# Twelve graph-network update steps and two graph layers over 3125 nodes

A Trainium2 kernel in raw Bass, and a series of changes to it. Each change is traced through the code, then its result is given.

For each batch of twelve five-node windows, DVE builds one-hot tables, PE multiplies them into PSUM banks 0 to 2 or 3 to 5, and ACT's `evict` stores 60 columns of the fp16 matrix `adj`. Between these batches the node rows are transposed, multiplied by `w_in` and passed through Tanh into `state`, which is split into the fp16 pair `hi` and `lo`. Each of the twelve steps multiplies `hi` and `lo` by `adj`, scales the sums, runs a Gelu layer and a Tanh layer, and updates `state`; two graph layers follow. A degree total that differs from `EDGES` raises `flag` and sends the engines into a fallback branch that rebuilds the sums. Explicit semaphores order everything, and several of them start with one free increment, `OPEN`.

## The inputs

The reference program's inputs, by name, type and shape:

~~~text
x: float32 [3125, 128]
src: int32 [53125]
dst: int32 [53125]
L0_gnn_W_in: float32 [128, 128]
L0_gnn_b_in: float32 [128]
L0_gnn_W1: float32 [128, 256]
L0_gnn_b1: float32 [256]
L0_gnn_W2: float32 [256, 128]
L0_gnn_b2: float32 [128]
L0_gnn_clearance: float32 [1]
L1_gnn_W1: float32 [128, 128]
L1_gnn_b1: float32 [128]
L1_gnn_W2: float32 [128, 128]
L1_gnn_b2: float32 [128]
~~~

## The kernel

This version passes the check below. Parts that the changes do not touch are left out, as marked.

~~~python
from contextlib import ExitStack
import concourse.bass as bass
from concourse import mybir
F32 = mybir.dt.float32
F16 = mybir.dt.float16
I32 = mybir.dt.int32
BF16 = mybir.dt.bfloat16
ALU = mybir.AluOpType
ACT = mybir.ActivationFunctionType
AX = mybir.AxisListType
NODES = 3125
P = 128
FULL = NODES // P
LAST = NODES - FULL * P
TILES = FULL + 1
SHORT = TILES - 1
STACK = 64
EDGES = 53125
FEAT = 128
HID = 256
STEPS = 12
DT = 0.5
EPS = 1e-5
GROUP_TILES = 4
GROUPS = [(0, 4), (4, 4), (8, 4), (12, 4), (16, 4), (21, 4), (20, 1)]
NG = len(GROUPS)
TAIL = NG - 1
SPANS = [(k0 * P, min(nt * P, NODES - k0 * P)) for k0, nt in GROUPS]
K_ORDER = [(k, g) for g, (k0, nt) in enumerate(GROUPS[:TAIL]) for k in range(k0, k0 + nt) if k != SHORT]
K_ORDER += [(SHORT, TAIL - 1), (GROUPS[TAIL][0], TAIL)]
K_FIRST = [e for e in K_ORDER if e[0] != SHORT] + [e for e in K_ORDER if e[0] == SHORT]
FIRST_BANK = [7, 6, 0, 1, 2, 6, 7]
HEAD = 2 * GROUP_TILES
LAST_HEAD = GROUP_TILES
WIN = 5
WINDOWS = NODES // WIN
WQ = 125
WCOLS = WINDOWS // WQ
WROW = TILES * WIN
SLOTS = 128
CHUNK = EDGES // WQ
BANK_WIN = 4
BANKS = 3
BATCH = BANKS * BANK_WIN
BATCHES = WINDOWS // BATCH
RUN = 2
EVERY = 4
TURN_AT = [2 + EVERY * g for g in range(NG)]
PROD_AT = [b + EVERY // 2 for b in TURN_AT]
LO_AT = [b + 4 for b in PROD_AT]
ENTRY_BATCHES = (LO_AT[-1] + 2) // 2 * 2
EARLY_TILES = 2
EARLY = EARLY_TILES * (BATCHES - ENTRY_BATCHES)
EARLY_PARTS = [(0, min(EARLY, FULL)), (0, max(EARLY - FULL, 0))]
PACK = 4096
LANES = 32
BLOCK = NODES // 5
HALVES = [(0, 313), (313, BLOCK - 313)]
SUB = 5
TURNS = CHUNK // SUB
OPEN = 1
SCRATCH = TILES * FEAT + 512 + 128 + 1024 + 256 + 512
SPLIT_TOP = 14
LN_SCALE = 2.0**11
ROW_BOUND = 12.0
def gnn_kernel(nc, x, src, dst, W_in, b_in, W1, b1, W2, b2, clearance, G1, gb1, G2, gb2, out):
    ctx = ExitStack()
    with ctx:
        def sb(name, shape, dt):
            return ctx.enter_context(nc.sbuf_tensor(name, shape, dt))
        def sem(name):
            return ctx.enter_context(nc.semaphore(name))
        rdeg_dram = nc.dram_tensor("rdeg_scratch", (NODES,), F32).ap()
        dinv_dram = nc.dram_tensor("dinv_scratch", (NODES,), F32).ap()
        deg_dram = nc.dram_tensor("deg_scratch", (NODES,), F32).ap()
        packed_dram = nc.dram_tensor("packed_scratch", (EDGES,), I32).ap()
        x2_dram = nc.dram_tensor("x2_scratch", (NODES, FEAT), F32).ap()
        rest_dram = nc.dram_tensor("rest_scratch", (TILES, P, NODES), F16).ap()
# ... lines 79 to 95 left out
        def col(n):
            at[0] += n
            return cols[:, at[0] - n:at[0]]
# ... lines 99 to 181 left out
        o = [0]
        def place(n, like=room):
            o[0] += n
            return like[:, o[0] - n:o[0]]
# ... lines 186 to 202 left out
        tall, talli = adj_flat[:, :].bitcast(F32), adj_flat[:, :].bitcast(I32)
        edge_i = place(WINDOWS, talli)
        lane_i = place(WINDOWS, talli)
        row_i = place(WINDOWS, talli)
        ones16 = place(1, tall).bitcast(F16)
        o[0] += o[0] % 2
        steps16 = place((WIN + 1) * (WINDOWS + 1) // 2, tall).bitcast(F16)[:, 0:(WIN + 1) * WINDOWS].rearrange(
            "p (d q) -> p d q", d=WIN + 1)
        assert o[0] <= TILES * NODES // 2
        ps = ctx.enter_context(nc.psum_tensor("ps", [128, 8, 512], F32))
        ps_agg = [ps[:, 0, :], ps[:, 1, :], ps[:, 2, :]]
        ps_hid = [ps[:, 3, :], ps[:, 4, :]]
        ps_hid_tail = [ps[:, 7, 0:P], ps[:, 7, P:2 * P]]
        ps_out = [ps[:, 5, :], ps[:, 6, :]]
# ... lines 217 to 317 left out
        def rows(t, dram, g):
            k0, nt = GROUPS[g]
            k1 = min(k0 + nt, FULL)
            pairs = [(t[:, k0:k1, :], dram[k0 * P:k1 * P, :].rearrange("(k p) f -> p k f", p=P))]
            if k0 + nt == TILES:
                pairs.append((t[0:LAST, SHORT, :], dram[FULL * P:NODES, :]))
            return pairs
        def parts(g):
            return 2 if sum(GROUPS[g]) == TILES else 1
        def tiles_of(t, g):
            k0, nt = GROUPS[g]
            return t[:, k0:k0 + nt, :].rearrange("p k f -> p (k f)")
        def window_layout(a):
            return a.rearrange("(g q d) -> q g d", g=WCOLS, q=WQ)
# ... lines 332 to 352 left out
            def store_norms(done):
                sp.dma_start(window_layout(rdeg_dram), rdeg[0:WQ, :].rearrange("p (g d) -> p g d", g=WCOLS)
                             ).then_inc(done, 16)
                sp.dma_start(window_layout(dinv_dram), dinv[0:WQ, :].rearrange("p (g d) -> p g d", g=WCOLS)
                             ).then_inc(done, 16)
            def load_norm_columns(done):
                with nc.allow_non_contiguous_dma("a column of one float per node"):
                    sp.dma_start(dinv_col[:, 0:FULL], dinv_dram[0:FULL * P].rearrange("(k p) -> p k", p=P)
                                 ).then_inc(done, 16)
                    sp.dma_start(dinv_col[0:LAST, SHORT:TILES],
                                 dinv_dram[FULL * P:NODES].rearrange("(k p) -> p k", p=LAST)).then_inc(done, 16)
# ... lines 364 to 419 left out
        def _(pool):
            big = dict(allow_small_or_imprecise_dtypes=True)
            nc.gpsimd.memset(e_in_d[:, CHUNK:CHUNK + 1], 1 << 20)
            nc.gpsimd.memset(state[:, SHORT, :], 0.0).then_inc(s_pad, 1)
            nc.gpsimd.iota(thresholds, pattern=[[WIN, WINDOWS]], base=0, channel_multiplier=0, **big)
            nc.gpsimd.iota(chunk_d[:, CHUNK + 1:CHUNK + 2], pattern=[[0, 1]], base=0, channel_multiplier=CHUNK, **big)
            nc.gpsimd.iota(wfirst, pattern=[[WQ * WIN, WCOLS]], base=0, channel_multiplier=WIN, **big).then_inc(s_const, 1)
            nc.gpsimd.memset(ident[:, :], 0.0).then_inc(s_ident, 1)
            pool.wait_ge(s_ident, 1)
            nc.gpsimd.memset(ones16, 1.0)
            nc.gpsimd.memset(ones_col, 1.0)
            nc.gpsimd.affine_select(out=ident[:, :], in_=ident[:, :], compare_op=ALU.not_equal, fill=1.0,
                                    base=0, pattern=[[-1, P]], channel_multiplier=1).then_inc(s_ident, 1)
            nc.gpsimd.memset(lo[:, SHORT, :], 0.0)
            nc.gpsimd.memset(bias_ones, 1.0)
# ... lines 435 to 456 left out
            for g in range(WCOLS):
                pool.wait_ge(s_start, g + 1)
                nc.gpsimd.indirect_dma_start(
                    wedge_i[:, g, :], None, packed_dram.rearrange("(n o) -> n o", o=1),
                    bass.IndirectOffsetOnAxis(ap=start_i[:, g:g + 1], axis=0)).then_inc(s_wedges[g], 16)
            pool.wait_ge(s_ln, 1)
            for g, (k0, nt) in enumerate(GROUPS):
# ... lines 464 to 466 left out
                last.then_inc(s_y, 1)
            pool.wait_ge(s_flag, 1)
            missed = pool.value_load(flag[0:1, 0:1], min_val=0, max_val=1)
            with pool.If(missed != 0):
# ... lines 471 to 473 left out
                def stream_rest(turn, g):
                    c0, n = SPANS[g]
                    with pool.Fori(0, TILES) as k:
                        pool.wait_ge(s_restu, (turn * NG + g) * TILES + k + OPEN)
                        pool.dma_start(rest_tile[:, 0:n],
                                       rest_dram[bass.ds(k, 1), :, c0:c0 + n].rearrange("k p d -> p (k d)")
                                       ).then_inc(s_rest[g], 16)
# ... lines 481 to 484 left out
        def _(pe):
# ... lines 486 to 488 left out
            for g in range(WCOLS):
                nc.tensor.matmul(ps[0:WQ, g, 0:CHUNK + 2], here[:, g * WQ:(g + 1) * WQ], chunk_d, start=True, stop=True
                                 ).then_inc(s_chunk, 1)
            pe.wait_ge(s_ident, 2)
            for g in range(WCOLS):
                pe.wait_ge(s_keys, g + 1)
                nc.tensor.transpose(ps[:, g, 0:WQ], wedge[:, g, :], ident[0:WQ, 0:WQ]).then_inc(s_keysT, 1)
            pe.wait_ge(s_steps, 1)
            for g in range(WCOLS):
                for d in range(WIN + 1):
                    mm = nc.tensor.matmul(ps[0:WQ, 6, g * (WIN + 1) + d:g * (WIN + 1) + d + 1],
                                          steps16[:, d, g * WQ:(g + 1) * WQ], ones16[:, 0:1], start=True, stop=True)
            mm.then_inc(s_counted, 1)
            def degree_total():
                pe.wait_ge(s_deg, 1)
                nc.tensor.matmul(ps[0:1, 6, 64:65], deg_sum[0:WQ, :], ones_col[0:WQ, :], start=True, stop=True
                                 ).then_inc(s_degsum, 1)
            def entry_transpose(g):
                k0, nt = GROUPS[g]
                pe.wait_ge(s_y, g + 1)
                if g == 0:
                    pe.wait_ge(s_flag, 1)
                else:
                    pe.wait_ge(s_yTc, g)
                for i in range(nt):
                    mm = nc.tensor.transpose(ps[:, 6, i * P:(i + 1) * P], state[:, k0 + i, :], ident[:, :])
                mm.then_inc(s_yT, 1)
            def entry_product(g, part):
                k0, nt = GROUPS[g]
                if part == 1:
                    for i in range(nt // 2, nt):
                        mm = nc.tensor.matmul(ps[:, 7, i * FEAT:(i + 1) * FEAT], yT[g % 2][:, i, :], w_in[:, :],
                                              start=False, stop=(i == nt - 1))
                    mm.then_inc(s_e, 1)
                    return
                pe.wait_ge(s_b_in, 64)
                pe.wait_ge(s_terms, 1)
                pe.wait_ge(s_yTc, g + 1)
                if g >= 1:
                    pe.wait_ge(s_upd, g)
                nc.tensor.matmul(ps[:, 7, 0:nt * FEAT], bias_ones,
                                 bias_terms.rearrange("p (o f) -> p o f", o=1).broadcast_to((terms, nt, FEAT)),
                                 start=True, stop=False)
                for i in range(nt // 2):
                    nc.tensor.matmul(ps[:, 7, i * FEAT:(i + 1) * FEAT], yT[g % 2][:, i, :], w_in[:, :],
                                     start=False, stop=False)
            def window(buf, w, bank, place):
                b, i_ = w // RUN, w % RUN
                target = bank[:, 0:BANK_WIN * WROW].rearrange("p (k c) -> p k c", k=TILES)
                return nc.tensor.matmul(target[:, :, place * WIN:(place + 1) * WIN], Lb[buf][:, b, :, i_],
                                        Rb[buf][:, b, :, i_].rearrange("p (k d) -> p k d", d=WIN),
                                        start=True, stop=True)
            def multiply(u, i):
                pe.wait_ge(s_lr[u], i + 1)
                pe.wait_ge(s_ev[u], i + OPEN)
                for w in range(BATCH):
                    mm = window(u, w, ps[:, 3 * u + w // BANK_WIN, :], w % BANK_WIN)
                mm.then_inc(s_mm[u], 1)
            for b in range(ENTRY_BATCHES):
                multiply(b % 2, b // 2)
                if b == 1:
                    degree_total()
                if b in TURN_AT:
                    entry_transpose(TURN_AT.index(b))
                if b in PROD_AT:
                    entry_product(PROD_AT.index(b), 0)
                if b - 1 in PROD_AT:
                    entry_product(PROD_AT.index(b - 1), 1)
            def first_sums(g, part):
                c0, n = SPANS[g]
                for at in range(*part):
                    k = K_FIRST[at][0]
                    for values in (hi, lo):
                        if values is hi or k != SHORT:
                            mm = nc.tensor.matmul(ps[:, FIRST_BANK[g], 0:n], values[:, k, :], adj[:, k, c0:c0 + n],
                                                  start=(at == 0 and values is hi), stop=(k == SHORT))
                return mm
            pe.wait_ge(s_lo, NG)
            for b in range(ENTRY_BATCHES, BATCHES):
                multiply(b % 2, b // 2)
                for place in range((b - ENTRY_BATCHES) * EARLY_TILES, (b - ENTRY_BATCHES + 1) * EARLY_TILES):
                    first_sums(place // FULL, (place % FULL, place % FULL + 1))
            pe.wait_ge(s_last[0], 1)
            pe.wait_ge(s_ev[0], BATCHES // 2 + OPEN)
            window(0, 0, ps[:, 0, :], 0).then_inc(s_last[1], 1)
            missed = pe.value_load(flag[0:1, 0:1], min_val=0, max_val=1)
            with pe.If(missed != 0):
                pe.wait_ge(s_last[2], 1)
                pe.wait_ge(g_conv, 1)
                def tile_sum(j, number, left):
                    first = (j * (TILES + 1) + number) * TURNS
                    pe.wait_ge(g_ready, first + 1)
                    for b, (c0, n) in enumerate(HALVES):
                        nc.tensor.matmul(ps[:, b, 0:n], g_zero, c625[:, c0:c0 + n], start=True, stop=False)
                    with pe.Fori(0, TURNS) as c:
                        pe.wait_ge(g_ready, first + c + 1)
                        for s in range(SUB):
                            for b, (c0, n) in enumerate(HALVES):
                                mm = nc.tensor.matmul(ps[:, b, 0:n], left(s), gR[:, s, c0:c0 + n],
                                                      start=False, stop=False)
                        mm.then_inc(g_done, 1)
                    for b, (c0, n) in enumerate(HALVES):
                        mm = nc.tensor.matmul(ps[:, b, 0:n], g_zero, c625[:, c0:c0 + n], start=False, stop=True)
                    mm.then_inc(g_tile, 1)
                with pe.Fori(0, 5) as j:
                    with pe.Fori(0, TILES) as k:
                        pe.wait_ge(g_kept, j * TILES + k + OPEN)
                        pe.wait_ge(g_degk, j + OPEN)
                        tile_sum(j, k, lambda s: gL[:, s, :])
                    pe.wait_ge(g_kept, j * TILES + TILES + OPEN)
                    tile_sum(j, TILES, lambda s: g_one)
                pe.wait_ge(g_degk, 5 + OPEN)
                for g in range(2):
                    first_sums(g, EARLY_PARTS[g])
                pe.wait_ge(g_apair, 16)
            def add_rest(turn, g, bank, r):
                n = SPANS[g][1]
                pe.wait_ge(s_rest[g], (turn * TILES + r + 1) * 16)
                nc.tensor.matmul(bank, hi[:, bass.ds(r, 1), :].rearrange("p k f -> p (k f)"), rest_tile[:, 0:n],
                                 start=False, stop=False)
                nc.tensor.matmul(bank, lo[:, bass.ds(r, 1), :].rearrange("p k f -> p (k f)"), rest_tile[:, 0:n],
                                 start=False, stop=False).then_inc(s_restu, 1)
            def edge_sums(turn, g, split, first, part=(0, TILES)):
                c0, n = SPANS[g]
                bank = ps_agg[2 if g == TAIL else g % 2][:, 0:n]
                his, los = split
                def product(values, k, is_first, is_last):
                    return nc.tensor.matmul(bank, values[:, k, :], adj[:, k, c0:c0 + n], start=is_first, stop=is_last)
                for at in range(*part):
                    k, owner = K_ORDER[at]
                    if g == 0 and owner == 0:
                        if at == 0:
                            pe.wait_ge(his, first + 1)
                            for i in range(GROUP_TILES):
                                product(hi, K_ORDER[i][0], i == 0, False)
                            pe.wait_ge(los, first + 1)
                            for i in range(GROUP_TILES):
                                mm = product(lo, K_ORDER[i][0], False, False)
                        continue
                    if g == 0:
                        pe.wait_ge(los, first + owner + 1)
                        if k == SHORT:
                            pe.wait_ge(s_pair, 16)
                    if k == K_ORDER[-1][0]:
                        with pe.If(missed != 0):
                            with pe.Fori(0, TILES) as r:
                                add_rest(turn, g, bank, r)
                    product(hi, k, at == 0, False)
                    if k != SHORT:
                        mm = product(lo, k, False, k == K_ORDER[-1][0])
                return mm
            pe.wait_ge(s_last[2], 1)
            pe.wait_ge(s_w, 16 * 8)
            def hidden(t, g):
                n = SPANS[g][1]
                pe.wait_ge(s_aggT, t * NG + g + 1 + OPEN)
                pe.wait_ge(s_gelu, t * 2 * NG + (2 * g if g < TAIL else 0) + OPEN)
                for h in range(2):
                    nc.tensor.matmul(ps_hid_tail[h] if g == TAIL else ps_hid[h][:, 0:n], w1[:, h * FEAT:(h + 1) * FEAT],
                                     agg[g == TAIL][:, 0:n], start=True, stop=True).then_inc(s_hid, 1)
            def outputs(t, g):
                nt = GROUPS[g][1]
                pe.wait_ge(s_gelu, t * 2 * NG + 2 * g + 2 + OPEN)
                pe.wait_ge(s_tanh, t * NG + (g if g < TAIL else 0) + OPEN)
                for i in range(nt):
                    for h in range(2):
                        mm = nc.tensor.matmul(ps_out[g == TAIL][:, i * FEAT:(i + 1) * FEAT],
                                              hid[g == TAIL][:, h, i * P:(i + 1) * P], w2[:, h, :],
                                              start=(h == 0), stop=(h == 1))
                mm.then_inc(s_out, 1)
            def step(t, last):
                for g in range(NG):
                    if g == 0:
                        edge_sums(t, 0, (s_hi, s_lo), t * NG, (HEAD, TILES)).then_inc(s_agg, 1)
                    else:
                        pe.wait_ge(s_aggT, t * NG + g - 1 + OPEN)
                        edge_sums(t, g, (s_hi, s_lo), t * NG).then_inc(s_agg, 1)
                    if g >= 2:
                        outputs(t, g - 2)
# ... lines 668 to 673 left out
                    edge_sums(STEPS, 0, (c_hi[0], c_lo[0]), 0, (0, LAST_HEAD))
                else:
                    edge_sums(t + 1, 0, (s_hi, s_lo), (t + 1) * NG, (0, HEAD))
                outputs(t, TAIL - 1)
                outputs(t, TAIL)
            def first_step():
                if EARLY_PARTS[1][1] < FULL:
                    first_sums(1, (EARLY_PARTS[1][1], FULL))
                for g in range(NG):
                    if g >= 2:
                        first_sums(g, (0, FULL))
                    pe.wait_ge(s_pair, 16)
                    c0, n = SPANS[g]
                    bank = ps[:, FIRST_BANK[g], 0:n]
                    with pe.If(missed != 0):
                        with pe.Fori(0, TILES) as r:
                            add_rest(0, g, bank, r)
                    first_sums(g, (FULL, TILES)).then_inc(s_agg, 1)
                    if g >= 3:
                        outputs(0, g - 3)
                    if g >= 2:
                        hidden(0, g - 2)
                edge_sums(1, 0, (s_hi, s_lo), NG, (0, GROUP_TILES))
                outputs(0, TAIL - 2)
                hidden(0, TAIL - 1)
                hidden(0, TAIL)
                edge_sums(1, 0, (s_hi, s_lo), NG, (GROUP_TILES, HEAD))
                outputs(0, TAIL - 1)
                outputs(0, TAIL)
# ... lines 703 to 706 left out
            for layer in range(2):
                def product(g):
# ... lines 709 to 712 left out
                    for i in range(nt):
                        mm = nc.tensor.matmul(ps_out[g == TAIL][:, i * FEAT:(i + 1) * FEAT],
                                              agg[g == TAIL][:, i * P:(i + 1) * P], wg[:, layer, :],
                                              start=True, stop=True)
                    mm.then_inc(c_out[layer], 1)
                if layer == 0:
                    pe.wait_ge(s_diag, 2)
                    for part in ((0, LAST_HEAD, 12), (1, 0, 12), (0, 12, 20), (1, 12, 20)):
                        edge_sums(STEPS, part[0], (c_hi[0], c_lo[0]), 0, part[1:])
                for g in range(NG):
# ... lines 723 to 726 left out
                    edge_sums(STEPS + layer, g, (c_hi[layer], c_lo[layer]), 0,
                              (20 if layer == 0 and g < 2 else 0, TILES)).then_inc(c_agg[layer], 1)
                    if g >= 1:
                        product(g - 1)
                    if layer == 0 and g == 3:
                        pe.wait_ge(s_sq, 1)
                        nc.tensor.matmul(ps[:, 7, 0:1], ones_all, top[:, 0:1], start=True, stop=True).then_inc(s_sqT, 1)
                product(TAIL)
        @block.scalar
        def _(act):
            def split_hi(group, state_count, factor):
                act.wait_ge(s_upd, state_count)
                nc.scalar.activation(tiles_of(hi, group), tiles_of(state, group), ACT.Copy, scale=factor
                                     ).then_inc(s_hi, 1)
            for done in (*s_ev, s_gelu, s_tanh):
                act.sem_inc(done, OPEN)
            with nc.allow_non_contiguous_dma("one float on every partition"):
                act.dma_start(decay, clearance.rearrange("(a f) -> a f", a=1).broadcast_to((128, 1))).then_inc(s_decay, 16)
            act.dma_start(w_in[:, :], W_in).then_inc(s_b_in, 16)
            act.wait_ge(s_b_room, 1)
            for p in (0, 32, 64):
# ... lines 748 to 758 left out
            def slot_edges(g):
                act.wait_ge(s_keysT, g + 1)
                nc.scalar.activation(edge_i[:, g * WQ:(g + 1) * WQ], ps[:, g, 0:WQ], ACT.Relu).then_inc(s_edge, 1)
            def slot_keys(g):
                act.wait_ge(s_bits, g + 1)
                q = slice(g * WQ, (g + 1) * WQ)
                nc.scalar.activation(key_l[:, q], row_i[:, q], ACT.Copy)
                nc.scalar.activation(key_r[:, q], lane_i[:, q], ACT.Copy).then_inc(s_kc, 1)
            slot_edges(0)
            for g in range(1, WCOLS):
                slot_edges(g)
                slot_keys(g - 1)
            slot_keys(WCOLS - 1)
            act.wait_ge(s_var, 1)
            nc.scalar.activation(ln_a[:, :], ln_b[:, :], ACT.Sqrt).then_inc(s_std, 1)
            def entry_copy(g):
                nt = GROUPS[g][1]
                act.wait_ge(s_yT, g + 1)
                if g >= 2:
                    act.wait_ge(s_e, g - 1)
                nc.scalar.activation(yT[g % 2][:, 0:nt, :], ps[:, 6, 0:nt * P].rearrange("p (k f) -> p k f", f=P),
                                     ACT.Relu).then_inc(s_yTc, 1)
            def entry_tanh(g):
                act.wait_ge(s_e, g + 1)
                nc.scalar.activation(tiles_of(state, g), ps[:, 7, 0:GROUPS[g][1] * FEAT], ACT.Tanh).then_inc(s_upd, 1)
            def evict(u, i):
                act.wait_ge(s_mm[u], i + 1 + OPEN)
                nc.scalar.activation(
                    adj[:, :, bass.ds((i * 2 + u) * BATCH * WIN, BATCH * WIN)].rearrange(
                        "p k (b c) -> p b k c", b=BANKS),
                    ps[:, 3 * u:3 * u + 3, 0:BANK_WIN * WROW].rearrange(
                        "p b (k c) -> p b k c", k=TILES), ACT.Copy).then_inc(s_ev[u], 1)
            for b in range(ENTRY_BATCHES):
                evict(b % 2, b // 2)
                if b == 2:
                    act.wait_ge(s_deg1, 1)
                    nc.scalar.activation(root[0:WQ, :], root[0:WQ, :], ACT.Sqrt).then_inc(s_sqrt, 1)
                if b in TURN_AT:
                    entry_copy(TURN_AT.index(b))
                if b - 1 in PROD_AT:
                    entry_tanh(PROD_AT.index(b - 1))
# ... lines 800 to 808 left out
            act.wait_ge(s_last[2], 1)
            act.dma_start(adj[STACK:P, SHORT, :], adj[0:STACK, SHORT, :]).then_inc(s_pair, 16)
            def gelu(t, g):
                n = SPANS[g][1]
                act.wait_ge(s_out, t * NG + (g if g < TAIL else 0) + OPEN)
                for h in range(2):
                    act.wait_ge(s_hid, t * 2 * NG + 2 * g + (2 if g == TAIL else h + 1) + OPEN)
                    nc.scalar.activation(hid[g == TAIL][:, h, 0:n],
                                         ps_hid_tail[h] if g == TAIL else ps_hid[h][:, 0:n], ACT.Gelu,
                                         bias=b1c[:, h:h + 1], scale=now_unscale
                                         ).then_inc(s_gelu, 1)
            def tanh(t, g):
                n = GROUPS[g][1] * FEAT
                act.wait_ge(s_bias, t * NG + g + 1)
                act.wait_ge(s_upd, (t + 1) * NG + g)
                nc.scalar.activation(act_out[:, 0:n], ps_out[g == TAIL][:, 0:n], ACT.Tanh
                                     ).then_inc(s_tanh, 1)
            def next_hi(t, g):
                split_hi(g, (t + 1) * NG + g + 1, next_scale[:, :])
            def step(t, last):
                def norm_hi(g):
                    act.wait_ge(s_t, g + 1)
                    nc.scalar.activation(tiles_of(hi, g), tiles_of(state, g), ACT.Relu).then_inc(c_hi[0], 1)
                act.wait_ge(s_now, t + 1)
                for g in range(1, TAIL):
# ... lines 834 to 890 left out
        def _(dve):
            chain = [0]
            def link(ins):
                chain[0] += 1
                ins.then_inc(s_v, 1)
                dve.wait_ge(s_v, chain[0])
            V = nc.vector
# ... lines 898 to 905 left out
            dve.wait_ge(s_src, 32)
            V.scalar_tensor_tensor(out=packed, in0=e_in_d[:, 0:CHUNK], scalar=float(PACK), in1=e_in_s, op0=ALU.mult,
                                   op1=ALU.add).then_inc(s_packed, 1)
            link(V.tensor_scalar(past, thresholds, chunk_d[:, CHUNK:CHUNK + 1], None, ALU.is_gt))
            V.scalar_tensor_tensor(out=here, in0=thresholds, scalar=first, in1=past, op0=ALU.is_gt, op1=ALU.subtract
                                   ).then_inc(s_here, 1)
            for g in range(WCOLS):
                dve.wait_ge(s_chunk, g + 1)
                link(V.tensor_scalar(junk[:, g, :], ps[0:WQ, g, 0:CHUNK], wfirst[:, g:g + 1], 0.0, ALU.is_lt, ALU.add,
                                     accum_out=found[:, g:g + 1]))
                link(V.tensor_scalar(start_f[:, g:g + 1], found[:, g:g + 1], ps[0:WQ, g, CHUNK + 1:CHUNK + 2], 0.0,
                                     ALU.add, ALU.max))
                V.tensor_scalar(start_i[:, g:g + 1], start_f[:, g:g + 1], float(EDGES - SLOTS), None, ALU.min
                                ).then_inc(s_start, 1)
            dve.wait_ge(s_decay, 16)
            link(V.tensor_scalar(keep, decay, 0.0, -DT, ALU.max, ALU.mult))
            link(V.tensor_scalar(keep, keep, 1.0, None, ALU.add))
            V.tensor_scalar(now_keep, keep, 1 / DT, None, ALU.mult)
            link(V.scalar_tensor_tensor(out=decay, in0=keep, scalar=-1.0, in1=keep, op0=ALU.mult, op1=ALU.max))
            V.memset(bound[:, 0:1], 2.0)
# ... lines 926 to 928 left out
            def power_of_two(dst_, inverse, src_):
                link(V.tensor_scalar(dst_.bitcast(I32), src_.bitcast(I32), 0x7F800000, None, ALU.bitwise_and))
                link(V.tensor_scalar(inverse.bitcast(I32), dst_.bitcast(I32), -1.0, float(254 << 23),
                                     ALU.mult, ALU.add))
            power_of_two(pow2, scale, bound)
            link(V.tensor_scalar(scale, scale, 2.0**SPLIT_TOP, None, ALU.mult))
            V.tensor_scalar(first_scale, scale[:, 0:1], 1 / DT, None, ALU.mult)
            V.tensor_scalar(unscale, pow2, 2.0**-SPLIT_TOP * DT, None, ALU.mult).then_inc(s_tab, 1)
            mv = mean_var[:, :].rearrange("p (k s) -> p k s", s=2)
            def row_statistics(g):
                k0, nt = GROUPS[g]
                for k in range(k0, k0 + nt):
                    last_ = V.bn_stats(stats[:, k, :], state[:, k, :])
                return last_
            def variances():
                for k in range(TILES):
                    last_ = V.bn_aggr(mv[:, k, :], stats[:, k, :])
                link(last_)
                return V.tensor_scalar(ln_b[:, :], mv[:, :, 1], EPS, None, ALU.add)
            def key_group(g):
                dve.wait_ge(s_wedges[g], 16)
                V.tensor_scalar(wedge[:, g, :], wedge_i[:, g, :], wbase[:, g:g + 1], float(LANES * 1023), ALU.subtract,
                                ALU.min).then_inc(s_keys, 1)
            def key_fields(g):
                dve.wait_ge(s_edge, g + 1)
                q = slice(g * WQ, (g + 1) * WQ)
                V.tensor_scalar(row_i[:, q], edge_i[:, q], P - 1, None, ALU.bitwise_and)
                V.tensor_scalar(lane_i[:, q], edge_i[:, q], 7, None, ALU.arith_shift_right).then_inc(s_bits, 1)
# ... lines 957 to 962 left out
                    key_group(g - 1)
            link(last)
            variances().then_inc(s_var, 1)
            def degree_steps():
                dve.wait_ge(s_kc, WCOLS)
                for d in range(WIN + 1):
                    last_ = V.tensor_scalar(steps16[:, d, :], key_r, float(LANES * d + 1), None, ALU.is_ge)
                last_.then_inc(s_steps, 1)
            def degrees():
                dve.wait_ge(s_counted, 1)
                sums = ps[0:WQ, 6, 0:WCOLS * (WIN + 1)].rearrange("p (g d) -> p g d", d=WIN + 1)
                link(V.tensor_copy(root[0:WQ, :].rearrange("p (g d) -> p g d", d=WIN), sums[:, :, 1:WIN + 1]))
                link(V.tensor_tensor(deg[0:WQ, :].rearrange("p (g d) -> p g d", d=WIN), sums[:, :, 0:WIN],
                                     root[0:WQ, :].rearrange("p (g d) -> p g d", d=WIN), ALU.subtract))
                V.tensor_reduce(deg_sum[0:WQ, :], deg[0:WQ, :], AX.X, ALU.add).then_inc(s_deg, 1)
                V.tensor_scalar(root[0:WQ, :], deg[0:WQ, :], 1.0, None, ALU.add).then_inc(s_deg1, 1)
                link(V.tensor_scalar(rdeg[0:WQ, :], deg[0:WQ, :], 1.0, None, ALU.max))
                link(V.reciprocal(rdeg[0:WQ, :], rdeg[0:WQ, :]))
            def norm_factors():
                dve.wait_ge(s_std, 1)
                link(V.reciprocal(ln_a[:, :], ln_a[:, :]))
                V.scalar_tensor_tensor(out=ln_b[:, :], in0=mv[:, :, 0], scalar=-1.0, in1=ln_a[:, :], op0=ALU.mult,
                                       op1=ALU.mult).then_inc(s_ln, 1)
            def lo_of(group, values, factor):
                k0, nt = GROUPS[group]
                k1 = min(k0 + nt, FULL)
# ... lines 989 to 996 left out
            def split_lo(group, hi_count, factor):
                dve.wait_ge(s_hi, hi_count)
                lo_of(group, state, factor).then_inc(s_lo, 1)
            def bias_of(row_, nt):
                return bias[:, row_:row_ + 1, :].broadcast_to((P, nt, FEAT))
            def one_hots(u, first_window, nw):
                b, w = max(nw // RUN, 1), min(nw, RUN)
                for buf, keys, counts in ((Lb[u], key_l, count_l), (Rb[u], key_r, count_r)):
                    m = buf.shape[2]
                    k_ = keys[:, bass.ds(first_window, nw)].rearrange("p (b o w) -> p b o w", o=1, w=w)
                    c_ = counts[:, :, 0:w].rearrange("p (o i) w -> p o i w", o=1)
                    last_ = V.tensor_tensor(buf[:, 0:b, :, 0:w], c_.broadcast_to((128, b, m, w)),
                                            k_.broadcast_to((128, b, m, w)), ALU.is_equal)
                return last_
            def batch(u, i):
                dve.wait_ge(s_mm[u], i + OPEN)
                one_hots(u, (i * 2 + u) * BATCH, BATCH).then_inc(s_lr[u], 1)
            dve.wait_ge(s_counts, 1)
            for b in range(ENTRY_BATCHES):
                dve.wait_ge(s_kc, min(b * BATCH + BATCH - 1, WINDOWS - 1) // WQ + 1)
                batch(b % 2, b // 2)
                if b == 0:
                    norm_factors()
                    degree_steps()
                if b == 1:
                    degrees()
                if b == 3:
                    dve.wait_ge(s_sqrt, 1)
                    V.reciprocal(dinv[0:WQ, :], root[0:WQ, :]).then_inc(s_norms, 1)
                if b == 2:
                    dve.wait_ge(s_degsum, 1)
                    link(V.tensor_copy(total[0:1, :], ps[0:1, 6, 64:65]))
                    V.tensor_scalar(flag[0:1, 0:1], total[0:1, :], float(EDGES), None, ALU.not_equal).then_inc(s_flag, 1)
                if b in LO_AT:
                    split_lo(LO_AT.index(b), LO_AT.index(b) + 1, first_scale)
            with dve.Fori(ENTRY_BATCHES // 2, BATCHES // 2) as i:
                for u in range(2):
                    batch(u, i)
            dve.wait_ge(s_mm[0], BATCHES // 2 + OPEN)
            one_hots(0, WINDOWS - 1, 1).then_inc(s_last[0], 1)
            missed = dve.value_load(flag[0:1, 0:1], min_val=0, max_val=1)
            with dve.If(missed != 0):
                dve.wait_ge(s_last[2], 1)
                dve.wait_ge(s_pair, 16)
                dve.wait_ge(s_norms_out, 32)
                dve.wait_ge(g_in, 32)
# ... lines 1043 to 1048 left out
                def turns(j, number, with_left):
                    first_turn = (j * (TILES + 1) + number) * TURNS
                    with dve.Fori(0, TURNS) as c:
                        dve.wait_ge(g_conv, j * per_block + number + 2)
                        dve.wait_ge(g_done, first_turn + c + OPEN)
                        for s in range(SUB):
# ... lines 1055 to 1057 left out
                            last_ = V.tensor_scalar(gR[:, s, :], c625, e_dst[:, at_], None, ALU.is_equal)
                        last_.then_inc(g_ready, 1)
                    dve.wait_ge(g_tile, j * (TILES + 1) + number + 1)
                per_block = TILES + 2
                with dve.Fori(0, 5) as j:
                    V.tensor_copy(e_sk, e_src).then_inc(g_conv, 1)
                    with dve.Fori(0, TILES) as k:
# ... lines 1065 to 1074 left out
                        last.then_inc(g_kept, 1)
                        V.tensor_scalar(e_sk, e_sk, -float(P), None, ALU.add).then_inc(g_conv, 1)
                    turns(j, TILES, False)
                    dve.wait_ge(g_degs, (j + OPEN) * 16)
                    for b, (c0, n_) in enumerate(HALVES):
                        last = V.tensor_copy(g_deg[:, c0:c0 + n_], ps[0:1, b, 0:n_])
                    last.then_inc(g_degk, 1)
                    V.tensor_scalar(e_dst, e_dst, -float(BLOCK), None, ALU.add).then_inc(g_conv, 1)
                dve.wait_ge(g_degl, 16)
                number = [0]
                def then(ins):
                    number[0] += 1
                    ins.then_inc(g_chain, 1)
                    dve.wait_ge(g_chain, number[0])
# ... lines 1089 to 1106 left out
            def means(t, g, first=False):
                c0, n_ = SPANS[g]
                dve.wait_ge(s_agg, t * NG + g + 1)
                dve.wait_ge(s_hid, t * 2 * NG + (2 * g if g < TAIL else 0) + OPEN)
                source = ps[:, FIRST_BANK[g], :] if first else ps_agg[2 if g == TAIL else g % 2]
                V.tensor_tensor(agg[g == TAIL][:, 0:n_], source[:, 0:n_],
                                row[:, c0:c0 + n_], ALU.mult).then_inc(s_aggT, 1)
            def add_bias(t, g):
                nt = GROUPS[g][1]
                dve.wait_ge(s_out, t * NG + g + 1 + OPEN)
                p_ = ps_out[g == TAIL][:, 0:nt * FEAT].rearrange("p (k f) -> p k f", f=FEAT)
                V.tensor_tensor(p_, p_, bias_of(1, nt), ALU.add).then_inc(s_bias, 1)
            def update(t, g):
                n_ = GROUPS[g][1] * FEAT
                dve.wait_ge(s_tanh, t * NG + g + 1 + OPEN)
                V.scalar_tensor_tensor(out=tiles_of(state, g), in0=tiles_of(state, g), scalar=now_keep,
                                       in1=act_out[:, 0:n_], op0=ALU.mult, op1=ALU.add).then_inc(s_upd, 1)
            def next_lo(t, g):
                split_lo(g, (t + 1) * NG + g + 1, next_scale[:, :])
            def step_scales(t):
                dve.wait_ge(s_hi, (t + 1) * NG)
                dve.wait_ge(s_lo, (t + 1) * NG)
                V.tensor_scalar(now_unscale, unscale[:, bass.ds(t, 1)], 1.0, None, ALU.mult)
                V.tensor_scalar(next_scale, scale[:, bass.ds(t + 1, 1)], 1.0, None, ALU.mult).then_inc(s_now, 1)
# ... lines 1131 to 1200 left out
            def norm_rows(g):
                k0, nt = GROUPS[g]
                dve.wait_ge(s_fac, 1 if g < 3 else 2 if g < 5 else 3)
                dve.wait_ge(s_x2o[g], 16 * parts(g))
                for k in range(k0, k0 + nt):
                    last_ = V.tensor_scalar(state[:, k, :], state[:, k, :], ln_a[:, k:k + 1], ln_b[:, k:k + 1],
                                            ALU.mult, ALU.add)
                last_.then_inc(s_t, 1)
            def norm_lo(g):
                dve.wait_ge(s_t, g + 1)
                dve.wait_ge(c_hi[0], g + 1)
                lo_of(g, state, None).then_inc(c_lo[0], 1)
# ... lines 1213 to 1250 left out
            def first_step():
                step_scales(0)
                means(0, 0, True)
                means(0, 1, True)
                for g in range(3):
                    add_bias(0, g)
                    update(0, g)
                    means(0, g + 2, True)
                dve.wait_ge(s_now, 1)
                next_lo(0, 0)
                add_bias(0, 3)
                next_lo(0, 1)
                update(0, 3)
                means(0, 5, True)
                means(0, 6, True)
                add_bias(0, 4)
                next_lo(0, 2)
                update(0, 4)
                next_lo(0, 3)
                next_lo(0, 4)
                add_bias(0, 5)
                update(0, 5)
                add_bias(0, 6)
                update(0, 6)
                next_lo(0, 5)
                dve.wait_ge(s_hi, 2 * NG)
                V.tensor_copy(now_keep, keep)
                next_lo(0, 6)
# ... lines 1279 to 1314 left out
                def next_layer_lo(g):
                    dve.wait_ge(c_hi[1], g + 1)
                    lo_of(g, state, top[:, 2:3]).then_inc(c_lo[1], 1)
# ... lines 1318 to 1350 left out
_INS = ["x", "src", "dst", "L0_gnn_W_in", "L0_gnn_b_in", "L0_gnn_W1", "L0_gnn_b1", "L0_gnn_W2", "L0_gnn_b2",
        "L0_gnn_clearance", "L1_gnn_W1", "L1_gnn_b1", "L1_gnn_W2", "L1_gnn_b2"]
_OUTS = [((NODES, FEAT), "float32")]
def kernel(**inputs):
# ... lines 1355 to 1360 left out
    for name in _INS:
        a = _np.ascontiguousarray(inputs[name])
        arrays[f"in_{name}_dram"] = a
        args.append(nc.dram_tensor(f"in_{name}_dram", a.shape, _mybir.dt.from_np(a.dtype), kind="ExternalInput").ap())
    for i, (shape, dtype) in enumerate(_OUTS):
        dt = _mybir.dt.from_np(_np.dtype(dtype))
        args.append(nc.dram_tensor(f"out_{i}_dram", shape, dt, kind="ExternalOutput").ap())
# ... lines 1368 to 1372 left out
~~~

## The check

Each version is built for the chip and then run in the instruction-level simulator with its race detector on. The run must end, and the outputs must be finite and agree with the reference within bounds. A version can fail by a data race (a PSUM bank conflict among them), a semaphore race, a deadlock, NaN or inf, wrong values, a read of memory that it has not written, or a refusal by the build. The simulator fills memory that was never written with NaN and refuses most reads of bytes that still belong to an earlier tile.

## Change 1, to the kernel above

~~~diff
--- before.py
+++ after.py
@@ -509,7 +509,7 @@
                 if g == 0:
                     pe.wait_ge(s_flag, 1)
                 else:
-                    pe.wait_ge(s_yTc, g)
+                    pe.wait_ge(s_upd, g)
                 for i in range(nt):
                     mm = nc.tensor.transpose(ps[:, 6, i * P:(i + 1) * P], state[:, k0 + i, :], ident[:, :])
                 mm.then_inc(s_yT, 1)
~~~

In `entry_transpose`, PE now waits on `s_upd` instead of `s_yTc` before transposing each group after the first into PSUM bank 6. Two things are to be checked: whether `s_upd` at `g` implies that `entry_copy` has finished reading the preceding group from bank 6, and whether `entry_tanh` can raise `s_upd` to `g` without anything PE issues after that wait.

`entry_copy(g - 1)` reads bank 6 on ACT and brings `s_yTc` to g. On PE, `entry_product(g - 1, 0)` passes `pe.wait_ge(s_yTc, g + 1)`, which for that group asks for g, and part 1 brings `s_e` to g. `entry_tanh(g - 1)` waits for that count in `s_e` before it adds to `s_upd`. In the entry each tanh adds one; the other printed increment, in `update`, belongs to the steps. So `s_upd` at g lies behind `s_yTc` at g through real waits, and the copy out of bank 6 is over.

PE meets the new wait at `TURN_AT[g]`, batch 4g+2. Both product parts of group g-1 were issued at 4g and 4g+1; for g=1 these are batches 4 and 5 against a wait at 6. ACT reaches `entry_tanh(g - 1)` in its iteration 4g+1, after evictions fed by multiplies up to 4g+1 and copies fed by transposes up to g-1. Its `s_deg1` wait rests on `s_counted`, which PE raises before the loop. All of that precedes the wait in PE's stream, so no circle closes.

Verdict: it passes the check.

Result: the version passed the check.

## Change 2, to the kernel above

~~~diff
--- before.py
+++ after.py
@@ -49,9 +49,10 @@
 PROD_AT = [b + EVERY // 2 for b in TURN_AT]
 LO_AT = [b + 4 for b in PROD_AT]
 ENTRY_BATCHES = (LO_AT[-1] + 2) // 2 * 2
+EARLY_FROM = LO_AT[0] + 2
 EARLY_TILES = 2
-EARLY = EARLY_TILES * (BATCHES - ENTRY_BATCHES)
-EARLY_PARTS = [(0, min(EARLY, FULL)), (0, max(EARLY - FULL, 0))]
+EARLY_PARTS = [(0, FULL), (0, min(EARLY_TILES * (BATCHES - ENTRY_BATCHES), FULL))]
+assert EARLY_FROM + FULL <= ENTRY_BATCHES
 PACK = 4096
 LANES = 32
 BLOCK = NODES // 5
@@ -509,7 +510,7 @@
                 if g == 0:
                     pe.wait_ge(s_flag, 1)
                 else:
-                    pe.wait_ge(s_yTc, g)
+                    pe.wait_ge(s_upd, g)
                 for i in range(nt):
                     mm = nc.tensor.transpose(ps[:, 6, i * P:(i + 1) * P], state[:, k0 + i, :], ident[:, :])
                 mm.then_inc(s_yT, 1)
@@ -517,20 +518,18 @@
                 k0, nt = GROUPS[g]
                 if part == 1:
                     for i in range(nt // 2, nt):
-                        mm = nc.tensor.matmul(ps[:, 7, i * FEAT:(i + 1) * FEAT], yT[g % 2][:, i, :], w_in[:, :],
+                        mm = nc.tensor.matmul(ps[:, 6, i * FEAT:(i + 1) * FEAT], yT[g % 2][:, i, :], w_in[:, :],
                                               start=False, stop=(i == nt - 1))
                     mm.then_inc(s_e, 1)
                     return
                 pe.wait_ge(s_b_in, 64)
                 pe.wait_ge(s_terms, 1)
                 pe.wait_ge(s_yTc, g + 1)
-                if g >= 1:
-                    pe.wait_ge(s_upd, g)
-                nc.tensor.matmul(ps[:, 7, 0:nt * FEAT], bias_ones,
+                nc.tensor.matmul(ps[:, 6, 0:nt * FEAT], bias_ones,
                                  bias_terms.rearrange("p (o f) -> p o f", o=1).broadcast_to((terms, nt, FEAT)),
                                  start=True, stop=False)
                 for i in range(nt // 2):
-                    nc.tensor.matmul(ps[:, 7, i * FEAT:(i + 1) * FEAT], yT[g % 2][:, i, :], w_in[:, :],
+                    nc.tensor.matmul(ps[:, 6, i * FEAT:(i + 1) * FEAT], yT[g % 2][:, i, :], w_in[:, :],
                                      start=False, stop=False)
             def window(buf, w, bank, place):
                 b, i_ = w // RUN, w % RUN
@@ -544,6 +543,15 @@
                 for w in range(BATCH):
                     mm = window(u, w, ps[:, 3 * u + w // BANK_WIN, :], w % BANK_WIN)
                 mm.then_inc(s_mm[u], 1)
+            def first_sums(g, part):
+                c0, n = SPANS[g]
+                for at in range(*part):
+                    k = K_FIRST[at][0]
+                    for values in (hi, lo):
+                        if values is hi or k != SHORT:
+                            mm = nc.tensor.matmul(ps[:, FIRST_BANK[g], 0:n], values[:, k, :], adj[:, k, c0:c0 + n],
+                                                  start=(at == 0 and values is hi), stop=(k == SHORT))
+                return mm
             for b in range(ENTRY_BATCHES):
                 multiply(b % 2, b // 2)
                 if b == 1:
@@ -554,20 +562,16 @@
                     entry_product(PROD_AT.index(b), 0)
                 if b - 1 in PROD_AT:
                     entry_product(PROD_AT.index(b - 1), 1)
-            def first_sums(g, part):
-                c0, n = SPANS[g]
-                for at in range(*part):
-                    k = K_FIRST[at][0]
-                    for values in (hi, lo):
-                        if values is hi or k != SHORT:
-                            mm = nc.tensor.matmul(ps[:, FIRST_BANK[g], 0:n], values[:, k, :], adj[:, k, c0:c0 + n],
-                                                  start=(at == 0 and values is hi), stop=(k == SHORT))
-                return mm
+                if EARLY_FROM <= b < EARLY_FROM + FULL:
+                    place = b - EARLY_FROM
+                    pe.wait_ge(s_lo, K_FIRST[place][1] + 1)
+                    first_sums(0, (place, place + 1))
             pe.wait_ge(s_lo, NG)
             for b in range(ENTRY_BATCHES, BATCHES):
                 multiply(b % 2, b // 2)
                 for place in range((b - ENTRY_BATCHES) * EARLY_TILES, (b - ENTRY_BATCHES + 1) * EARLY_TILES):
-                    first_sums(place // FULL, (place % FULL, place % FULL + 1))
+                    if place < FULL:
+                        first_sums(1, (place, place + 1))
             pe.wait_ge(s_last[0], 1)
             pe.wait_ge(s_ev[0], BATCHES // 2 + OPEN)
             window(0, 0, ps[:, 0, :], 0).then_inc(s_last[1], 1)
@@ -677,22 +681,29 @@
                 outputs(t, TAIL - 1)
                 outputs(t, TAIL)
             def first_step():
-                if EARLY_PARTS[1][1] < FULL:
-                    first_sums(1, (EARLY_PARTS[1][1], FULL))
-                for g in range(NG):
-                    if g >= 2:
-                        first_sums(g, (0, FULL))
-                    pe.wait_ge(s_pair, 16)
+                def rest_and_short(g):
                     c0, n = SPANS[g]
                     bank = ps[:, FIRST_BANK[g], 0:n]
                     with pe.If(missed != 0):
                         with pe.Fori(0, TILES) as r:
                             add_rest(0, g, bank, r)
                     first_sums(g, (FULL, TILES)).then_inc(s_agg, 1)
-                    if g >= 3:
-                        outputs(0, g - 3)
-                    if g >= 2:
-                        hidden(0, g - 2)
+                if EARLY_PARTS[1][1] < FULL:
+                    first_sums(1, (EARLY_PARTS[1][1], FULL))
+                first_sums(2, (0, FULL))
+                pe.wait_ge(s_pair, 16)
+                for g in range(3):
+                    rest_and_short(g)
+                for g in range(3, NG):
+                    if g == 3:
+                        first_sums(g, (0, HEAD))
+                        hidden(0, 0)
+                        first_sums(g, (HEAD, FULL))
+                    else:
+                        first_sums(g, (0, FULL))
+                    rest_and_short(g)
+                    outputs(0, g - 3)
+                    hidden(0, g - 2)
                 edge_sums(1, 0, (s_hi, s_lo), NG, (0, GROUP_TILES))
                 outputs(0, TAIL - 2)
                 hidden(0, TAIL - 1)
@@ -780,7 +791,7 @@
                                      ACT.Relu).then_inc(s_yTc, 1)
             def entry_tanh(g):
                 act.wait_ge(s_e, g + 1)
-                nc.scalar.activation(tiles_of(state, g), ps[:, 7, 0:GROUPS[g][1] * FEAT], ACT.Tanh).then_inc(s_upd, 1)
+                nc.scalar.activation(tiles_of(state, g), ps[:, 6, 0:GROUPS[g][1] * FEAT], ACT.Tanh).then_inc(s_upd, 1)
             def evict(u, i):
                 act.wait_ge(s_mm[u], i + 1 + OPEN)
                 nc.scalar.activation(
~~~

Group 0's `first_sums` move into the entry batches on bank 7, entry products and tanh move to bank 6, and `first_step` is reordered. Two things are to be checked: whether `adj` columns `0:512` and each tile of `hi` and `lo` are written before `first_sums` reads them, and whether `s_yTc` and `s_upd` order all of bank 6's transposes, products and reads.

`evict` for batch b writes columns 60b to 60b+59, so columns 0:512 end in batch 8. The first new call stands at b=10, behind `multiply(0, 5)`, which needs `s_ev[0]` at 6: `OPEN` plus batches 0, 2, 4, 6, 8. `multiply(1, 4)` needed `s_ev[1]` at 5, covering 1, 3, 5, 7. For `hi` and `lo`, PE waits for `s_lo` at owner+1, and `split_lo` itself waits for `s_hi` at owner+1. DVE issues `split_lo(g)` in iteration 8+4g, ahead of the one-hots that PE's batch 10+4g consumes; group 6's, in iteration 32, precedes those of batch 33. The columns and tiles are ready and the waits can be met.

In bank 6, `s_yT` orders transpose before copy, `s_yTc` copy before product, `s_e` product before tanh, and `s_upd` tanh before the next transpose. `s_flag` guards the first transpose. Group 1's sums start at b=34 behind 17 even evictions; the last, batch 32, follows `entry_tanh(6)` of iteration 29 on ACT's strict FIFO. Every pair of accesses is ordered.

Verdict: it passes the check.

Result: the version passed the check.

## Change 3, on top of change 2

This one passes the check and is taken as given; later changes start from it.

~~~diff
--- before.py
+++ after.py
@@ -207,8 +207,7 @@
         row_i = place(WINDOWS, talli)
         ones16 = place(1, tall).bitcast(F16)
         o[0] += o[0] % 2
-        steps16 = place((WIN + 1) * (WINDOWS + 1) // 2, tall).bitcast(F16)[:, 0:(WIN + 1) * WINDOWS].rearrange(
-            "p (d q) -> p d q", d=WIN + 1)
+        steps16 = [adj[:, 20 + 2 * (d // 3), WINDOWS * (2 + d % 3):WINDOWS * (3 + d % 3)] for d in range(WIN + 1)]
         assert o[0] <= TILES * NODES // 2
         ps = ctx.enter_context(nc.psum_tensor("ps", [128, 8, 512], F32))
         ps_agg = [ps[:, 0, :], ps[:, 1, :], ps[:, 2, :]]
@@ -494,22 +493,21 @@
             for g in range(WCOLS):
                 pe.wait_ge(s_keys, g + 1)
                 nc.tensor.transpose(ps[:, g, 0:WQ], wedge[:, g, :], ident[0:WQ, 0:WQ]).then_inc(s_keysT, 1)
-            pe.wait_ge(s_steps, 1)
-            for g in range(WCOLS):
-                for d in range(WIN + 1):
-                    mm = nc.tensor.matmul(ps[0:WQ, 6, g * (WIN + 1) + d:g * (WIN + 1) + d + 1],
-                                          steps16[:, d, g * WQ:(g + 1) * WQ], ones16[:, 0:1], start=True, stop=True)
-            mm.then_inc(s_counted, 1)
+            def degree_counts():
+                pe.wait_ge(s_steps, 1)
+                for g in range(WCOLS):
+                    for d in range(WIN + 1):
+                        mm = nc.tensor.matmul(ps[0:WQ, 7, g * (WIN + 1) + d:g * (WIN + 1) + d + 1],
+                                              steps16[d][:, g * WQ:(g + 1) * WQ], ones16[:, 0:1], start=True, stop=True)
+                mm.then_inc(s_counted, 1)
             def degree_total():
                 pe.wait_ge(s_deg, 1)
-                nc.tensor.matmul(ps[0:1, 6, 64:65], deg_sum[0:WQ, :], ones_col[0:WQ, :], start=True, stop=True
+                nc.tensor.matmul(ps[0:1, 7, 64:65], deg_sum[0:WQ, :], ones_col[0:WQ, :], start=True, stop=True
                                  ).then_inc(s_degsum, 1)
             def entry_transpose(g):
                 k0, nt = GROUPS[g]
                 pe.wait_ge(s_y, g + 1)
-                if g == 0:
-                    pe.wait_ge(s_flag, 1)
-                else:
+                if g >= 1:
                     pe.wait_ge(s_upd, g)
                 for i in range(nt):
                     mm = nc.tensor.transpose(ps[:, 6, i * P:(i + 1) * P], state[:, k0 + i, :], ident[:, :])
@@ -555,6 +553,8 @@
             for b in range(ENTRY_BATCHES):
                 multiply(b % 2, b // 2)
                 if b == 1:
+                    degree_counts()
+                if b == 4:
                     degree_total()
                 if b in TURN_AT:
                     entry_transpose(TURN_AT.index(b))
@@ -564,6 +564,8 @@
                     entry_product(PROD_AT.index(b - 1), 1)
                 if EARLY_FROM <= b < EARLY_FROM + FULL:
                     place = b - EARLY_FROM
+                    if place == 0:
+                        pe.wait_ge(s_flag, 1)
                     pe.wait_ge(s_lo, K_FIRST[place][1] + 1)
                     first_sums(0, (place, place + 1))
             pe.wait_ge(s_lo, NG)
@@ -578,6 +580,11 @@
             missed = pe.value_load(flag[0:1, 0:1], min_val=0, max_val=1)
             with pe.If(missed != 0):
                 pe.wait_ge(s_last[2], 1)
+                for g in range(2):
+                    if EARLY_PARTS[g][1]:
+                        c0, n = SPANS[g]
+                        nc.tensor.matmul(ps[:, FIRST_BANK[g], 0:n], hi[:, 0, :], adj[:, 0, c0:c0 + n],
+                                         start=False, stop=True)
                 pe.wait_ge(g_conv, 1)
                 def tile_sum(j, number, left):
                     first = (j * (TILES + 1) + number) * TURNS
@@ -603,7 +610,8 @@
                     tile_sum(j, TILES, lambda s: g_one)
                 pe.wait_ge(g_degk, 5 + OPEN)
                 for g in range(2):
-                    first_sums(g, EARLY_PARTS[g])
+                    if EARLY_PARTS[g][1]:
+                        first_sums(g, EARLY_PARTS[g])
                 pe.wait_ge(g_apair, 16)
             def add_rest(turn, g, bank, r):
                 n = SPANS[g][1]
@@ -775,6 +783,8 @@
                 q = slice(g * WQ, (g + 1) * WQ)
                 nc.scalar.activation(key_l[:, q], row_i[:, q], ACT.Copy)
                 nc.scalar.activation(key_r[:, q], lane_i[:, q], ACT.Copy).then_inc(s_kc, 1)
+            act.wait_ge(s_ident, 2)
+            nc.scalar.activation(root[:, 0:1], ones_col, ACT.Sqrt)
             slot_edges(0)
             for g in range(1, WCOLS):
                 slot_edges(g)
@@ -801,7 +811,7 @@
                         "p b (k c) -> p b k c", k=TILES), ACT.Copy).then_inc(s_ev[u], 1)
             for b in range(ENTRY_BATCHES):
                 evict(b % 2, b // 2)
-                if b == 2:
+                if b == 4:
                     act.wait_ge(s_deg1, 1)
                     nc.scalar.activation(root[0:WQ, :], root[0:WQ, :], ACT.Sqrt).then_inc(s_sqrt, 1)
                 if b in TURN_AT:
@@ -977,11 +987,11 @@
             def degree_steps():
                 dve.wait_ge(s_kc, WCOLS)
                 for d in range(WIN + 1):
-                    last_ = V.tensor_scalar(steps16[:, d, :], key_r, float(LANES * d + 1), None, ALU.is_ge)
+                    last_ = V.tensor_scalar(steps16[d], key_r, float(LANES * d + 1), None, ALU.is_ge)
                 last_.then_inc(s_steps, 1)
             def degrees():
                 dve.wait_ge(s_counted, 1)
-                sums = ps[0:WQ, 6, 0:WCOLS * (WIN + 1)].rearrange("p (g d) -> p g d", d=WIN + 1)
+                sums = ps[0:WQ, 7, 0:WCOLS * (WIN + 1)].rearrange("p (g d) -> p g d", d=WIN + 1)
                 link(V.tensor_copy(root[0:WQ, :].rearrange("p (g d) -> p g d", d=WIN), sums[:, :, 1:WIN + 1]))
                 link(V.tensor_tensor(deg[0:WQ, :].rearrange("p (g d) -> p g d", d=WIN), sums[:, :, 0:WIN],
                                      root[0:WQ, :].rearrange("p (g d) -> p g d", d=WIN), ALU.subtract))
@@ -1028,15 +1038,15 @@
                 batch(b % 2, b // 2)
                 if b == 0:
                     norm_factors()
+                if b == 1:
                     degree_steps()
-                if b == 1:
+                if b == 3:
                     degrees()
-                if b == 3:
+                if b == 6:
                     dve.wait_ge(s_sqrt, 1)
                     V.reciprocal(dinv[0:WQ, :], root[0:WQ, :]).then_inc(s_norms, 1)
-                if b == 2:
                     dve.wait_ge(s_degsum, 1)
-                    link(V.tensor_copy(total[0:1, :], ps[0:1, 6, 64:65]))
+                    link(V.tensor_copy(total[0:1, :], ps[0:1, 7, 64:65]))
                     V.tensor_scalar(flag[0:1, 0:1], total[0:1, :], float(EDGES), None, ALU.not_equal).then_inc(s_flag, 1)
                 if b in LO_AT:
                     split_lo(LO_AT.index(b), LO_AT.index(b) + 1, first_scale)
~~~

## Change 4, on top of change 3

~~~diff
--- before.py
+++ after.py
@@ -207,7 +207,8 @@
         row_i = place(WINDOWS, talli)
         ones16 = place(1, tall).bitcast(F16)
         o[0] += o[0] % 2
-        steps16 = [adj[:, 20 + 2 * (d // 3), WINDOWS * (2 + d % 3):WINDOWS * (3 + d % 3)] for d in range(WIN + 1)]
+        steps16 = place((WIN + 1) * (WINDOWS + 1) // 2, tall).bitcast(F16)[:, 0:(WIN + 1) * WINDOWS].rearrange(
+            "p (d q) -> p d q", d=WIN + 1)
         assert o[0] <= TILES * NODES // 2
         ps = ctx.enter_context(nc.psum_tensor("ps", [128, 8, 512], F32))
         ps_agg = [ps[:, 0, :], ps[:, 1, :], ps[:, 2, :]]
@@ -498,7 +499,7 @@
                 for g in range(WCOLS):
                     for d in range(WIN + 1):
                         mm = nc.tensor.matmul(ps[0:WQ, 7, g * (WIN + 1) + d:g * (WIN + 1) + d + 1],
-                                              steps16[d][:, g * WQ:(g + 1) * WQ], ones16[:, 0:1], start=True, stop=True)
+                                              steps16[:, d, g * WQ:(g + 1) * WQ], ones16[:, 0:1], start=True, stop=True)
                 mm.then_inc(s_counted, 1)
             def degree_total():
                 pe.wait_ge(s_deg, 1)
@@ -930,14 +931,6 @@
             link(V.tensor_scalar(past, thresholds, chunk_d[:, CHUNK:CHUNK + 1], None, ALU.is_gt))
             V.scalar_tensor_tensor(out=here, in0=thresholds, scalar=first, in1=past, op0=ALU.is_gt, op1=ALU.subtract
                                    ).then_inc(s_here, 1)
-            for g in range(WCOLS):
-                dve.wait_ge(s_chunk, g + 1)
-                link(V.tensor_scalar(junk[:, g, :], ps[0:WQ, g, 0:CHUNK], wfirst[:, g:g + 1], 0.0, ALU.is_lt, ALU.add,
-                                     accum_out=found[:, g:g + 1]))
-                link(V.tensor_scalar(start_f[:, g:g + 1], found[:, g:g + 1], ps[0:WQ, g, CHUNK + 1:CHUNK + 2], 0.0,
-                                     ALU.add, ALU.max))
-                V.tensor_scalar(start_i[:, g:g + 1], start_f[:, g:g + 1], float(EDGES - SLOTS), None, ALU.min
-                                ).then_inc(s_start, 1)
             dve.wait_ge(s_decay, 16)
             link(V.tensor_scalar(keep, decay, 0.0, -DT, ALU.max, ALU.mult))
             link(V.tensor_scalar(keep, keep, 1.0, None, ALU.add))
@@ -955,6 +948,14 @@
             link(V.tensor_scalar(scale, scale, 2.0**SPLIT_TOP, None, ALU.mult))
             V.tensor_scalar(first_scale, scale[:, 0:1], 1 / DT, None, ALU.mult)
             V.tensor_scalar(unscale, pow2, 2.0**-SPLIT_TOP * DT, None, ALU.mult).then_inc(s_tab, 1)
+            for g in range(WCOLS):
+                dve.wait_ge(s_chunk, g + 1)
+                link(V.tensor_scalar(junk[:, g, :], ps[0:WQ, g, 0:CHUNK], wfirst[:, g:g + 1], 0.0, ALU.is_lt, ALU.add,
+                                     accum_out=found[:, g:g + 1]))
+                link(V.tensor_scalar(start_f[:, g:g + 1], found[:, g:g + 1], ps[0:WQ, g, CHUNK + 1:CHUNK + 2], 0.0,
+                                     ALU.add, ALU.max))
+                V.tensor_scalar(start_i[:, g:g + 1], start_f[:, g:g + 1], float(EDGES - SLOTS), None, ALU.min
+                                ).then_inc(s_start, 1)
             mv = mean_var[:, :].rearrange("p (k s) -> p k s", s=2)
             def row_statistics(g):
                 k0, nt = GROUPS[g]
@@ -987,7 +988,7 @@
             def degree_steps():
                 dve.wait_ge(s_kc, WCOLS)
                 for d in range(WIN + 1):
-                    last_ = V.tensor_scalar(steps16[d], key_r, float(LANES * d + 1), None, ALU.is_ge)
+                    last_ = V.tensor_scalar(steps16[:, d, :], key_r, float(LANES * d + 1), None, ALU.is_ge)
                 last_.then_inc(s_steps, 1)
             def degrees():
                 dve.wait_ge(s_counted, 1)
~~~

`steps16` returns to its place in `adj_flat` after `ones16`, and the DVE loop producing `start_i` moves behind the scale computations. Two things are to be checked: whether no wait now ahead of that loop depends on `s_start`, and whether the `steps16` bytes stay disjoint from what `evict` writes until `degree_counts` has read them.

The printed wait that is newly ahead of the `start_i` loop is `dve.wait_ge(s_decay, 16)`, besides the `s_v` waits inside `link`. `s_decay` comes from a DMA that ACT issues before its first printed wait. `s_start` is awaited by Pool for the gathers, and neither of these waits rests on it.

`steps16` is again one run of 6 × 625 = 3750 fp16 elements inside the 25 × 3125 of `adj`. A tile begins every 3125 elements, so wherever the run starts it holds columns 0 to 59 of some tile: 3124 + 60 is below 3750. `evict(0, 0)` writes exactly those columns in every tile.

That eviction waits for `s_mm[0]` at 2. `batch(0, 0)` already needed 1, so the second increment is `multiply(0, 0)`, which waits for `s_lr[0]` from DVE's `batch(0, 0)`. DVE issues `degree_steps` later, in iteration 1 after `batch(1, 0)`. ACT is therefore ordered after DVE's instructions through `batch(0, 0)` and no further, and `s_steps` ties DVE to PE alone. The two writes of the same `adj` bytes race; on a chip the counts or the adjacency could be spoiled.

Verdict: it fails with a data race.

Result: the version failed with a data race.

~~~text
RaceCondition: Single-core race (core 0)
WRITE(adj) without proper synchronization with prior op WRITE(adj) which is DVE instruction #108, but this WRITE is only synchronized with DVE instructions through #102.
Prior Instruction I-5476 : DVE TensorScalarPtr out=[dt.float16@adj_set+18397:[[78126, 128], [1, 625]]] in=[dt.float16@scratch_set+7204:[[11264, 128], [1, 625]], 33] op0=AluOpType.is_ge reverse0=False op1=AluOpType.bypass reverse1=False apply_transpose=False is_tensor_scalar_addr=False is_scalar_tensor_tensor=False is_tensor_tensor_scan=False negate_second_output=False 
[cut]
~~~
